# DLRM inference: embedding lookups, pairwise products and a three-layer top network

A Trainium2 kernel in raw Bass, and a series of changes to it. Each change is traced through the code, then its result is given.

The kernel scores 512 samples in T = 4 tiles of 128. For the eight smallest tables the vector and scalar engines build one-hot blocks, and the tensor engine multiplies them with a hi/lo split of each table into PL and PM; the other 18 features are gathered by indirect DMA, transposed through TP[0] and TP[1], and copied into ET. For each tile, products writes Gram blocks into GP, the scalar and vector engines copy them into S, swap rearranges them into z, and pair_transposes, layer1, layer2 and score run the top network through PM and PL. Hand-written counting semaphores order everything: s_tp and s_et guard TP, s_gram, s_sa and s_sv guard GP, and s_z, s_zc, s_l1, s_h1, s_l2 and s_h2 guard PM, PL, zT and h1T.

## The inputs

The reference program's inputs, by name, type and shape:

~~~text
r_dense_features: float32 [512, 128]
ids: int32 [512, 26]
tbl_0: float32 [12500, 128]
tbl_1: float32 [1250, 128]
tbl_2: float32 [125000, 128]
tbl_3: float32 [12500, 128]
tbl_4: float32 [1250, 128]
tbl_5: float32 [1000, 128]
tbl_6: float32 [12500, 128]
tbl_7: float32 [1250, 128]
tbl_8: float32 [1250, 128]
tbl_9: float32 [12500, 128]
tbl_10: float32 [12500, 128]
tbl_11: float32 [1000, 128]
tbl_12: float32 [1000, 128]
tbl_13: float32 [1000, 128]
tbl_14: float32 [1250, 128]
tbl_15: float32 [12500, 128]
tbl_16: float32 [1250, 128]
tbl_17: float32 [12500, 128]
tbl_18: float32 [12500, 128]
tbl_19: float32 [1250, 128]
tbl_20: float32 [1000, 128]
tbl_21: float32 [1250, 128]
tbl_22: float32 [1250, 128]
tbl_23: float32 [1250, 128]
tbl_24: float32 [1000, 128]
tbl_25: float32 [1000, 128]
W_top1: float32 [607, 512]
b_top1: float32 [512]
W_top2: float32 [512, 256]
b_top2: float32 [256]
W_top3: float32 [256, 1]
~~~

## The kernel

This version passes the check below.

~~~python
import concourse.bass as bass
from concourse import mybir
from contextlib import ExitStack
P = 128
F = 26
NF = F + 1
SLOT = 32
T = 4
SH = NF // 2
ROWS = NF + SH
ZF = 9
ZT = NF // ZF
ZP = ZF * SH
QB = 4
TABLE_ROWS = [12500, 1250, 125000, 12500, 1250, 1000, 12500, 1250, 1250, 12500, 12500, 1000, 1000, 1000,
              1250, 12500, 1250, 12500, 12500, 1250, 1000, 1250, 1250, 1250, 1000, 1000]
NP = 8
PICKED = sorted(range(F), key=lambda f: TABLE_ROWS[f])[:NP]
GATHERED = [f for f in range(F) if f not in PICKED]
NGA = len(GATHERED)
SLOTS = GATHERED + [F] + PICKED
OP = 125
CH = [TABLE_ROWS[f] // OP for f in PICKED]
MAXCH = max(CH)
ACT_BLOCKS = 1
BUF = 3
RING = 12
NG = -(-(NGA + 1) // QB)
H1, H2 = 512, 256
def dlrm_kernel(nc, x, ids, ids_picked, tables, w_pairs, w_dense, b1, w2, b2, w3, out):
    fp32, fp32r, i32 = mybir.dt.float32, mybir.dt.float32r, mybir.dt.int32
    ALU, ACT = mybir.AluOpType, mybir.ActivationFunctionType
    with ExitStack() as ctx:
        def sb(name, shape, dt=fp32):
            return ctx.enter_context(nc.sbuf_tensor(name, shape, dt))
        def ps(name, shape):
            return ctx.enter_context(nc.psum_tensor(name, shape, fp32))
        def sem(name):
            return ctx.enter_context(nc.semaphore(name))
        idx = sb("idx", [P, T, F], i32)
        rows = sb("rows", [P, 2, NGA, P])
        idp = sb("idp", [OP, BUF, T, P], i32)
        key = sb("key", [OP, len(set(CH)), MAXCH])
        keyi = sb("keyi", [OP, len(set(CH)), MAXCH], i32)
        raw = sb("raw", [OP, BUF, MAXCH, P])
        hi = sb("hi", [OP, 2, MAXCH, P], fp32r)
        lo = sb("lo", [OP, 2, MAXCH, P], fp32r)
        dist = sb("dist", [OP, T * P])
        hot = sb("hot", [OP, RING, T * P], fp32r)
        dense = sb("dense", [P, T, P])
        ET = sb("ET", [P, T, SLOT, P // SLOT, SLOT])
        xT = sb("xT", [P, T, P])
        S = sb("S", [P, 2, NF, SLOT])
        G = sb("G", [P, ROWS, SLOT])
        z = sb("z", [P, 2, NF, SH])
        zT = sb("zT", [P, 2, ZT, P])
        h1T = sb("h1T", [P, H1 // P, P])
        h2 = sb("h2", [P, H2])
        h2w = sb("h2w", [P, H2])
        y = sb("y", [P, T])
        wp = sb("wp", [P, ZT, H1])
        wd = sb("wd", [P, 2, H1])
        wds = sb("wds", [P, H1])
        w2s = sb("w2s", [P, H1 // P, H2])
        b2s = sb("b2s", [P, H2])
        w3s = sb("w3s", [P, H2])
        zero = sb("zero", [P, P])
        ident = sb("ident", [P, P])
        TP = [ps(f"TP{i}", [P, QB, P]) for i in range(2)]
        GP = [ps(f"GP{i}", [P, 2, 512]) for i in range(2)]
        PL = ps("PL", [P, H1])
        PM = ps("PM", [P, 512])
        s_ids, s_x, s_wp, s_wd, s_w2, s_bw = (sem(n) for n in ("s_ids", "s_x", "s_wp", "s_wd", "s_w2", "s_bw"))
        s_gath = [[sem(f"s_gath{t}_{n}") for n in range(NG)] for t in range(T)]
        s_zero = sem("s_zero")
        s_ident = sem("s_ident")
        s_fill = sem("s_fill")
        s_wds = sem("s_wds")
        s_tp = sem("s_tp")
        s_et = sem("s_et")
        s_key = sem("s_key")
        s_raw = [[sem(f"s_raw{b}"), sem(f"s_idp{b}")] for b in range(BUF)]
        s_hi = sem("s_hi")
        s_lo = sem("s_lo")
        s_hot = [sem("s_hot0"), sem("s_hot1")]
        s_dist = sem("s_dist")
        s_used = sem("s_used")
        s_pc = sem("s_pc")
        s_gram = sem("s_gram")
        s_sa = sem("s_sa")
        s_sv = sem("s_sv")
        s_g = sem("s_g")
        s_zp = sem("s_zp")
        s_z = sem("s_z")
        s_zc = sem("s_zc")
        s_l1 = sem("s_l1")
        s_h1 = sem("s_h1")
        s_l2 = sem("s_l2")
        s_h2 = sem("s_h2")
        s_y = sem("s_y")
        s_out = sem("s_out")
        block = ctx.enter_context(nc.Block())
        PB = [PL, PM]
        def slots(n):
            return range(QB * n, min(QB * n + QB, NGA + 1))
        def used(j):
            return sum(CH[:j])
        def builder(j, c):
            return 0 if c >= CH[j] - ACT_BLOCKS else 1
        def built(e, j, c):
            return sum(len([b for b in range(CH[i]) if builder(i, b) == e and (i < j or b <= c)]) for i in range(j + 1))
        def kind(j):
            return sorted(set(CH)).index(CH[j])
        def banks(t, m):
            first = NG * (t + 1)
            ends = [first + 1, first + 2, first + 3, first + NG] if 0 <= t < T - 1 else [0] * 4
            return range(max(ends[m - 1] if m else first, NP - 1), ends[m])
        def circular():
            return bass.AP(G[:, :, :].tensor, G[:, :, :].offset + SLOT,
                           [list(G[:, :, :].ap[0]), [SLOT + 1, NF], [SLOT, SH]])
        def load_ids(queue, j):
            queue.dma_start(idp[:, j % BUF, :, :].rearrange("k t p -> k (t p)"),
                            ids_picked[j:j + 1, :, :].rearrange("a t p -> a (t p)").to_broadcast([OP, T * P])
                            ).then_inc(s_raw[j % BUF][1], 16)
        @block.sync
        def _(sp):
            sp.dma_start(idx[:, :, :], ids.rearrange("(p t) f -> p t f", t=T)).then_inc(s_ids, 16)
            def load_picked(j):
                if j >= BUF:
                    sp.wait_ge(s_lo, j - BUF + 1)
                sp.dma_start(raw[:, j % BUF, 0:CH[j], :],
                             tables[PICKED[j]].rearrange("(p c) d -> p c d", p=OP)).then_inc(s_raw[j % BUF][0], 16)
                if j >= BUF:
                    for e in range(2):
                        sp.wait_ge(s_hot[e], built(e, j - BUF, CH[j - BUF] - 1))
                if j >= 1:
                    load_ids(sp, j)
            for j in range(BUF):
                load_picked(j)
            sp.dma_start(dense[:, :, :], x.rearrange("(p t) d -> p t d", t=T)).then_inc(s_x, 16)
            sp.dma_start(wd[:, :, :], w_dense.rearrange("a k n -> k a n")).then_inc(s_wd, 16)
            sp.dma_start(wp[0:ZP, :, :], w_pairs.rearrange("i k n -> k i n")).then_inc(s_wp, 16)
            sp.dma_start(wp[ZP:ZP + 1, ZT - 1, :], b1.rearrange("(a n) -> a n", a=1)).then_inc(s_wp, 16)
            sp.dma_start(w2s[:, :, :], w2.rearrange("(c k) n -> k c n", k=P)).then_inc(s_w2, 16)
            sp.dma_start(b2s[:, :], b2.rearrange("(a n) -> a n", a=1).to_broadcast([P, H2])).then_inc(s_bw, 16)
            sp.dma_start(w3s[:, :], w3.rearrange("n a -> a n").to_broadcast([P, H2])).then_inc(s_bw, 16)
            for j in range(BUF, NP):
                load_picked(j)
            sp.wait_ge(s_y, T)
            sp.dma_start(out.rearrange("(p t) a -> p (t a)", t=T), y[:, :]).then_inc(s_out, 16)
            sp.wait_ge(s_out, 16)
        @block.gpsimd
        def _(pool):
            nc.gpsimd.memset(zero[:, :], 0.0).then_inc(s_zero, 1)
            pool.wait_ge(s_zero, 1)
            nc.gpsimd.affine_select(out=ident[:, :], in_=zero[:, :], compare_op=ALU.not_equal, fill=1.0,
                                    base=0, pattern=[[-1, P]], channel_multiplier=1).then_inc(s_ident, 1)
            for k, ch in enumerate(sorted(set(CH))):
                nc.gpsimd.iota(keyi[:, k, :], pattern=[[1, MAXCH]], base=0, channel_multiplier=ch).then_inc(s_key, 1)
            pool.wait_ge(s_ids, 16)
            for t in range(T):
                for k, f in enumerate(GATHERED):
                    if t >= 2 and k % QB == 0:
                        pool.wait_ge(s_tp, NG * (t - 2) + k // QB + 1)
                    pool.indirect_dma_start(
                        out=rows[:, t % 2, k, :], out_offset=None, in_=tables[f],
                        in_offset=bass.IndirectOffsetOnAxis(ap=idx[:, t, f:f + 1], axis=0),
                    ).then_inc(s_gath[t][k // QB], 16)
        def copy_features(eng, copy, i):
            t, n = i // NG, i % NG
            eng.wait_ge(s_tp, i + 1)
            fs = slots(n)
            if fs[-1] == NGA:
                copy(xT[:, t, :], TP[i % 2][:, len(fs) - 1, :])
            copy(ET[:, t, :, :, fs[0]:fs[-1] + 1].rearrange("d r q f -> d f q r"),
                 TP[i % 2][:, 0:len(fs), :].rearrange("d f (q r) -> d f q r", r=SLOT)).then_inc(s_et, 1)
        def copy_products(eng, copy, done, t, m, quadrants):
            if t >= 2 and m == 0:
                eng.wait_ge(s_g, 2 * (t - 1))
            k = 4 * t + m
            eng.wait_ge(s_gram, k + 1)
            for j in quadrants:
                q = slice(SLOT * j, SLOT * (j + 1))
                src = GP[k % 2][q, :, 0:16 * NF].rearrange("p b (r c) -> p b r c", r=4)[:, :, :, NF * j:NF * (j + 1)]
                dst = S[q, t % 2, :, 8 * m:8 * m + 8].rearrange("p g (b r) -> p b r g", b=2)
                last = copy(dst, src)
            last.then_inc(done, 1)
        @block.scalar
        def _(act):
            def copy(dst, src):
                return nc.scalar.activation(dst, src, ACT.Copy)
            def pairs(t):
                act.wait_ge(s_z, t + 1)
                if t == 0:
                    act.wait_ge(s_fill, 1)
                if t >= 2:
                    act.wait_ge(s_l1, t - 1)
                copy(zT[0:ZP, t % 2, :, :], PM[0:ZP, 0:ZT * P].rearrange("k (i p) -> k i p", i=ZT)).then_inc(s_zc, 1)
            def relu1(t):
                act.wait_ge(s_l1, t + 1)
                if t >= 1:
                    act.wait_ge(s_l2, t)
                nc.scalar.activation(h1T[:, :, :].rearrange("k c p -> k (c p)"), PL[:, :], ACT.Relu).then_inc(s_h1, 1)
            def split_hi(j):
                act.wait_ge(s_raw[j % BUF][0], 16 * (j // BUF + 1))
                if j >= 2:
                    act.wait_ge(s_used, used(j - 1))
                copy(hi[:, j % 2, 0:CH[j], :], raw[:, j % BUF, 0:CH[j], :]).then_inc(s_hi, 1)
            def picked(j):
                act.wait_ge(s_used, used(j + 1))
                copy(ET[:, :, :, :, NGA + 1 + j].rearrange("d t r q -> d t q r"),
                     PB[j % 2][:, :].rearrange("d (t q r) -> d t q r", t=T, r=SLOT)).then_inc(s_pc, 1)
            def one_hot(j):
                act.wait_ge(s_raw[j % BUF][1], 16 * (j // BUF + 1))
                if j == 0:
                    act.wait_ge(s_key, len(set(CH)) + 1)
                for c in range(CH[j]):
                    q = used(j) + c
                    if builder(j, c) != 0:
                        continue
                    b = built(0, j, c)
                    if b > 1:
                        act.wait_ge(s_hot[0], b - 1)
                    nc.scalar.activation(dist[:, :], idp[:, j % BUF, :, :].rearrange("k t p -> k (t p)"), ACT.Abs,
                                         bias=key[:, kind(j), c:c + 1], scale=-1.0).then_inc(s_dist, 1)
                    act.wait_ge(s_dist, b)
                    if q >= RING:
                        act.wait_ge(s_used, q - RING + 1)
                    nc.scalar.activation(hot[:, q % RING, :], dist[:, :], ACT.Relu,
                                         bias=1.0, scale=-1.0).then_inc(s_hot[0], 1)
            load_ids(act, 0)
            split_hi(0)
            one_hot(0)
            for j in range(NP):
                if j + 1 < NP:
                    split_hi(j + 1)
                    one_hot(j + 1)
                if j == 0:
                    nc.scalar.memzero(ET[:, :, :, :, NF:SLOT]).then_inc(s_fill, 1)
                if j >= 1:
                    copy_features(act, copy, j - 1)
                picked(j)
            for t in range(T + 1):
                for m in range(4):
                    if t < T:
                        copy_products(act, copy, s_sa, t, m, (0, 1))
                    if t >= 1 and m == 1:
                        pairs(t - 1)
                    if t >= 1 and m == 2:
                        relu1(t - 1)
                    for i in banks(t, m):
                        copy_features(act, copy, i)
        @block.vector
        def _(dve):
            def copy(dst, src):
                return nc.vector.tensor_copy(dst, src)
            def swap(t):
                dve.wait_ge(s_sa, 4 * (t + 1))
                dve.wait_ge(s_sv, 4 * (t + 1))
                if t >= 1:
                    dve.wait_ge(s_zp, t)
                nc.vector.transpose(G[:, 0:NF, :], S[:, t % 2, :, :]).then_inc(s_g, 1)
                nc.vector.transpose(G[:, NF:ROWS, :], S[:, t % 2, 0:SH, :]).then_inc(s_g, 1)
                dve.wait_ge(s_g, 2 * (t + 1))
                if t >= 2:
                    dve.wait_ge(s_z, t - 1)
                copy(z[:, t % 2, :, :], circular()).then_inc(s_zp, 1)
            def score(t):
                dve.wait_ge(s_l2, t + 1)
                if t == 0:
                    dve.wait_ge(s_bw, 32)
                if t >= 1:
                    dve.wait_ge(s_y, t)
                nc.vector.tensor_tensor(h2[:, :], PM[:, 0:H2], b2s[:, :], ALU.add).then_inc(s_h2, 1)
                dve.wait_ge(s_h2, t + 1)
                nc.vector.scalar_tensor_tensor(out=h2w[:, :], in0=h2[:, :], scalar=0.0, in1=w3s[:, :],
                                               op0=ALU.max, op1=ALU.mult,
                                               accum_out=y[:, t:t + 1]).then_inc(s_y, 1)
            def split_lo(j):
                dve.wait_ge(s_hi, j + 1)
                if j >= 2:
                    dve.wait_ge(s_used, used(j - 1))
                nc.vector.tensor_tensor(lo[:, j % 2, 0:CH[j], :], raw[:, j % BUF, 0:CH[j], :],
                                        hi[:, j % 2, 0:CH[j], :].bitcast(fp32), ALU.subtract).then_inc(s_lo, 1)
            def one_hot(j):
                dve.wait_ge(s_raw[j % BUF][1], 16 * (j // BUF + 1))
                for c in range(CH[j]):
                    q = used(j) + c
                    if builder(j, c) != 1:
                        continue
                    if q >= RING:
                        dve.wait_ge(s_used, q - RING + 1)
                    nc.vector.tensor_scalar(hot[:, q % RING, :], idp[:, j % BUF, :, :].rearrange("k t p -> k (t p)"),
                                            key[:, kind(j), c:c + 1], None, ALU.is_equal).then_inc(s_hot[1], 1)
            nc.vector.memset(zT[:, :, :, :], 1.0).then_inc(s_fill, 1)
            dve.wait_ge(s_key, len(set(CH)))
            copy(key[:, :, :], keyi[:, :, :]).then_inc(s_key, 1)
            dve.wait_ge(s_key, len(set(CH)) + 1)
            for j in range(NP):
                one_hot(j)
                split_lo(j)
            dve.wait_ge(s_wd, 16)
            nc.vector.tensor_tensor(wds[:, :], wd[:, 0, :], wd[:, 1, :], ALU.add).then_inc(s_wds, 1)
            for t in range(T + 1):
                if t < T:
                    for m in range(4):
                        copy_products(dve, copy, s_sv, t, m, (2, 3))
                    swap(t)
                if t >= 1:
                    score(t - 1)
        @block.tensor
        def _(pe):
            def look_up(j):
                if j >= 2:
                    pe.wait_ge(s_pc, j - 1)
                for c in range(CH[j]):
                    if c == 0:
                        pe.wait_ge(s_hi, j + 1)
                    pe.wait_ge(s_hot[builder(j, c)], built(builder(j, c), j, c))
                    nc.tensor.matmul(PB[j % 2][:, :], hi[:, j % 2, c, :], hot[:, (used(j) + c) % RING, :],
                                     start=c == 0, stop=False)
                for c in range(CH[j]):
                    if c == 0:
                        pe.wait_ge(s_lo, j + 1)
                    nc.tensor.matmul(PB[j % 2][:, :], lo[:, j % 2, c, :], hot[:, (used(j) + c) % RING, :],
                                     start=False, stop=c == CH[j] - 1).then_inc(s_used, 1)
            def transposes(i):
                t, n = i // NG, i % NG
                fs = slots(n)
                pe.wait_ge(s_gath[t][n], 16 * len([f for f in fs if f < NGA]))
                if i >= 2:
                    pe.wait_ge(s_et, i - 1)
                if i == NG - 1:
                    pe.wait_ge(s_x, 16)
                for k, f in enumerate(fs):
                    src = rows[:, t % 2, f, :] if f < NGA else dense[:, t, :]
                    last = nc.tensor.transpose(TP[i % 2][:, k, :], src, ident[:, :])
                last.then_inc(s_tp, 1)
            def products(t, m):
                if m == 0:
                    pe.wait_ge(s_et, NG * (t + 1))
                    if t == 0:
                        pe.wait_ge(s_pc, NP)
                        pe.wait_ge(s_fill, 2)
                k = 4 * t + m
                if k >= 2:
                    pe.wait_ge(s_sa, k - 1)
                    pe.wait_ge(s_sv, k - 1)
                for r in range(8 * m, 8 * m + 8):
                    four = ET[:, t, r, :, :]
                    c = 4 * NF * (r % 4)
                    last = nc.tensor.matmul(GP[k % 2][:, (r // 4) % 2, c:c + 4 * NF], four, four[:, :, 0:NF],
                                            start=True, stop=True)
                last.then_inc(s_gram, 1)
            def pair_transposes(t):
                pe.wait_ge(s_zp, t + 1)
                if t >= 1:
                    pe.wait_ge(s_h2, t)
                for i in range(ZT):
                    last = nc.tensor.transpose(PM[0:ZP, P * i:P * (i + 1)], z[:, t % 2, ZF * i:ZF * (i + 1), :], ident[:, :])
                last.then_inc(s_z, 1)
            def layer1(t):
                if t == 0:
                    pe.wait_ge(s_wds, 1)
                    pe.wait_ge(s_wp, 32)
                if t >= 1:
                    pe.wait_ge(s_h1, t)
                pe.wait_ge(s_zc, t + 1)
                for n in range(0, H1, P):
                    nc.tensor.matmul(PL[:, n:n + P], wds[:, n:n + P], xT[:, t, :], start=True, stop=False)
                    for i in range(ZT):
                        k = ZP + (i == ZT - 1)
                        last = nc.tensor.matmul(PL[:, n:n + P], wp[0:k, i, n:n + P], zT[0:k, t % 2, i, :],
                                                start=False, stop=i == ZT - 1)
                last.then_inc(s_l1, 1)
            def layer2(t):
                if t == 0:
                    pe.wait_ge(s_w2, 16)
                pe.wait_ge(s_h1, t + 1)
                for c in range(H1 // P):
                    last = nc.tensor.matmul(PM[:, 0:H2], h1T[:, c, :], w2s[:, c, :],
                                            start=c == 0, stop=c == H1 // P - 1)
                last.then_inc(s_l2, 1)
            pe.wait_ge(s_ident, 1)
            for j in range(NP):
                look_up(j)
                if j >= 1:
                    transposes(j - 1)
            for t in range(T + 1):
                for m in range(4):
                    if t < T:
                        products(t, m)
                    if t >= 1 and m == 1:
                        pair_transposes(t - 1)
                    if t >= 1 and m == 2:
                        layer1(t - 1)
                    for i in banks(t, m):
                        transposes(i)
                if t >= 1:
                    layer2(t - 1)
def pair_rows():
    order = []
    for i in range(NF):
        for s in range(1, SH + 1):
            a, b = sorted((SLOTS[i], SLOTS[(i + s) % NF]))
            if b == F:
                order.append(P + a)
            else:
                order.append(P + F + a * F - a * (a + 1) // 2 + b - a - 1)
    return order
def kernel(**inputs):
    import numpy as np
    import concourse.bacc as bacc
    from concourse import mybir as mb
    from concourse.bass_utils import run_bass_kernel_spmd
    w1 = np.asarray(inputs["W_top1"])
    arrays = {name: np.ascontiguousarray(a) for name, a in inputs.items() if name != "W_top1"}
    arrays["w_pairs"] = np.ascontiguousarray(w1[pair_rows()].reshape(ZT, ZP, H1))
    arrays["w_dense"] = np.ascontiguousarray(np.stack([w1[0:P], w1[-P:]]))
    arrays["ids_picked"] = np.ascontiguousarray(arrays["ids"].reshape(P, T, F)[:, :, PICKED].transpose(2, 1, 0))
    nc = bacc.Bacc("TRN2", target_bir_lowering=False, num_devices=1)
    ap = {name: nc.dram_tensor("in_" + name, a.shape, mb.dt.from_np(a.dtype), kind="ExternalInput").ap()
          for name, a in arrays.items()}
    batch = arrays["ids"].shape[0]
    out = nc.dram_tensor("out_0", (batch, 1), mb.dt.float32, kind="ExternalOutput").ap()
    dlrm_kernel(nc, ap["r_dense_features"], ap["ids"], ap["ids_picked"], [ap[f"tbl_{f}"] for f in range(F)],
                ap["w_pairs"], ap["w_dense"], ap["b_top1"], ap["W_top2"], ap["b_top2"], ap["W_top3"], out)
    r = run_bass_kernel_spmd(nc, [{"in_" + name: a for name, a in arrays.items()}], core_ids=[0])
    return r.results[0]["out_0"]
~~~

## The check

Each version is built for the chip and then run in the instruction-level simulator with its race detector on. The run must end, and the outputs must be finite and agree with the reference within bounds. A version can fail by a data race (a PSUM bank conflict among them), a semaphore race, a deadlock, NaN or inf, wrong values, a read of memory that it has not written, or a refusal by the build. The simulator fills memory that was never written with NaN and refuses most reads of bytes that still belong to an earlier tile.

## Change 1, to the kernel above

~~~diff
--- before.py
+++ after.py
@@ -23,6 +23,7 @@
 CH = [TABLE_ROWS[f] // OP for f in PICKED]
 MAXCH = max(CH)
 ACT_BLOCKS = 1
+WARM = 20
 BUF = 3
 RING = 12
 NG = -(-(NGA + 1) // QB)
@@ -113,11 +114,17 @@
             return sorted(set(CH)).index(CH[j])
         def banks(t, m):
             first = NG * (t + 1)
-            ends = [first + 1, first + 2, first + 3, first + NG] if 0 <= t < T - 1 else [0] * 4
+            if not 0 <= t < T - 1:
+                return range(0)
+            ends = [first + 2, first + 4, first + NG, first + NG] if t == 0 else \
+                [first + 1, first + 2, first + 3, first + NG]
             return range(max(ends[m - 1] if m else first, NP - 1), ends[m])
         def circular():
             return bass.AP(G[:, :, :].tensor, G[:, :, :].offset + SLOT,
                            [list(G[:, :, :].ap[0]), [SLOT + 1, NF], [SLOT, SH]])
+        def load_table(queue, j):
+            queue.dma_start(raw[:, j % BUF, 0:CH[j], :],
+                            tables[PICKED[j]].rearrange("(p c) d -> p c d", p=OP)).then_inc(s_raw[j % BUF][0], 16)
         def load_ids(queue, j):
             queue.dma_start(idp[:, j % BUF, :, :].rearrange("k t p -> k (t p)"),
                             ids_picked[j:j + 1, :, :].rearrange("a t p -> a (t p)").to_broadcast([OP, T * P])
@@ -128,13 +135,12 @@
             def load_picked(j):
                 if j >= BUF:
                     sp.wait_ge(s_lo, j - BUF + 1)
-                sp.dma_start(raw[:, j % BUF, 0:CH[j], :],
-                             tables[PICKED[j]].rearrange("(p c) d -> p c d", p=OP)).then_inc(s_raw[j % BUF][0], 16)
+                if j >= 1:
+                    load_table(sp, j)
                 if j >= BUF:
                     for e in range(2):
                         sp.wait_ge(s_hot[e], built(e, j - BUF, CH[j - BUF] - 1))
-                if j >= 1:
-                    load_ids(sp, j)
+                load_ids(sp, j)
             for j in range(BUF):
                 load_picked(j)
             sp.dma_start(dense[:, :, :], x.rearrange("(p t) d -> p t d", t=T)).then_inc(s_x, 16)
@@ -228,7 +234,7 @@
                         act.wait_ge(s_used, q - RING + 1)
                     nc.scalar.activation(hot[:, q % RING, :], dist[:, :], ACT.Relu,
                                          bias=1.0, scale=-1.0).then_inc(s_hot[0], 1)
-            load_ids(act, 0)
+            load_table(act, 0)
             split_hi(0)
             one_hot(0)
             for j in range(NP):
@@ -237,19 +243,20 @@
                     one_hot(j + 1)
                 if j == 0:
                     nc.scalar.memzero(ET[:, :, :, :, NF:SLOT]).then_inc(s_fill, 1)
+                picked(j)
                 if j >= 1:
                     copy_features(act, copy, j - 1)
-                picked(j)
-            for t in range(T + 1):
+            for t in range(T):
                 for m in range(4):
-                    if t < T:
-                        copy_products(act, copy, s_sa, t, m, (0, 1))
+                    copy_products(act, copy, s_sa, t, m, (0, 1))
                     if t >= 1 and m == 1:
                         pairs(t - 1)
-                    if t >= 1 and m == 2:
+                    if t >= 1 and m == (3 if t == T - 1 else 2):
                         relu1(t - 1)
                     for i in banks(t, m):
                         copy_features(act, copy, i)
+            pairs(T - 1)
+            relu1(T - 1)
         @block.vector
         def _(dve):
             def copy(dst, src):
@@ -355,7 +362,7 @@
             def pair_transposes(t):
                 pe.wait_ge(s_zp, t + 1)
                 if t >= 1:
-                    pe.wait_ge(s_h2, t)
+                    pe.wait_ge(s_h2, min(t, T - 2))
                 for i in range(ZT):
                     last = nc.tensor.transpose(PM[0:ZP, P * i:P * (i + 1)], z[:, t % 2, ZF * i:ZF * (i + 1), :], ident[:, :])
                 last.then_inc(s_z, 1)
@@ -376,28 +383,34 @@
             def layer2(t):
                 if t == 0:
                     pe.wait_ge(s_w2, 16)
+                pe.wait_ge(s_zc, min(t + 2, T) if t == T - 2 else t + 1)
                 pe.wait_ge(s_h1, t + 1)
                 for c in range(H1 // P):
                     last = nc.tensor.matmul(PM[:, 0:H2], h1T[:, c, :], w2s[:, c, :],
                                             start=c == 0, stop=c == H1 // P - 1)
                 last.then_inc(s_l2, 1)
             pe.wait_ge(s_ident, 1)
+            for k in range(WARM):
+                nc.tensor.transpose(PL[:, 0:P], ident[:, :], ident[:, :])
             for j in range(NP):
                 look_up(j)
                 if j >= 1:
                     transposes(j - 1)
-            for t in range(T + 1):
+            for t in range(T):
                 for m in range(4):
-                    if t < T:
-                        products(t, m)
+                    products(t, m)
                     if t >= 1 and m == 1:
                         pair_transposes(t - 1)
-                    if t >= 1 and m == 2:
+                    if t >= 1 and m == (3 if t == T - 1 else 2):
                         layer1(t - 1)
                     for i in banks(t, m):
                         transposes(i)
-                if t >= 1:
+                if 1 <= t < T - 1:
                     layer2(t - 1)
+            pair_transposes(T - 1)
+            layer2(T - 2)
+            layer1(T - 1)
+            layer2(T - 1)
 def pair_rows():
     order = []
     for i in range(NF):
~~~

The change adds warm-up transposes into PL, moves table 0's load to the scalar queue, takes feature banks at earlier steps in the first tile, and reorders the end so pair_transposes(T - 1) precedes layer2(T - 2). Two things are to be checked: whether score(T - 2) has read PM before layer2(T - 1) writes it, and whether picked(j) ahead of copy_features leaves no circular wait with the tensor block.

The tensor block ends with `pair_transposes(T - 1)`, `layer2(T - 2)`, `layer1(T - 1)`, `layer2(T - 1)`. With T = 4, `pe.wait_ge(s_h2, min(t, T - 2))` asks for 2, which score(0) and score(1) supply. layer2(2) writes PM[:, 0:256] and raises s_l2 to 3, which releases score(2) to read those columns on the vector engine.

Before layer2(3) writes them again, it waits for s_zc at 4 and s_h1 at 4, both raised by the scalar block. relu1(3) itself waits only for s_l1 at 4 and s_l2 at 3, from the tensor block. The last vector work the tensor block has waited for is the copy in swap(3), through s_zp at 4, and score(2) comes after it. So nothing orders score(2)'s read against layer2(3)'s write in the PM bank, a collision by the Trainium skill's PSUM page.

picked(j) needs look_up(j). Ahead of that, transposes(j - 2) needs s_et at j - 3, and the scalar block has already passed copy_features(j - 2). No circle forms there; the race on PM remains.

Verdict: it fails with a data race.

Result: the version failed with a data race.

~~~text
PsumBankConflict: PSUM bank conflict (core 0): PE WRITE(PM) and the earlier DVE READ(PM) both use PSUM bank 7, partitions 0-31, and nothing orders them: the earlier instruction is DVE instruction #118 and engine PE is only synchronized with DVE instructions through #117. Two engines may not access one 2048-byte PSUM bank within the same 32-partition quadrant at the same time, reads included and whether or not their bytes overlap (here partitions 0-127 on DVE and 0-127 on PE): the bank is one single-ported RAM per partition and the hardware does not arbitrate. On trn2 the NEFF runs to completion and NRT reports TRAINIUM_NC_ERROR_TYPE_PSUM_COLLISION (NRT_EXEC_COMPLETED_WITH_ERR, code 1004), a colliding read can return corrupted data and a colliding Activation or DVE write is mostly dropped; measured for every pairing of a PE write, an Activation read or write and a DVE read or write in one block, clean across quadrants and across banks. Order the two with a semaphore wait, or put them on different banks. (neuron-cc's scheduler fences such pairs, in a pass concourse does not run; Tile serializes the accesses to each PSUM bank.)
[cut]
~~~

## Change 2, to the kernel above

~~~diff
--- before.py
+++ after.py
@@ -113,7 +113,10 @@
             return sorted(set(CH)).index(CH[j])
         def banks(t, m):
             first = NG * (t + 1)
-            ends = [first + 1, first + 2, first + 3, first + NG] if 0 <= t < T - 1 else [0] * 4
+            if not 0 <= t < T - 1:
+                return range(0)
+            ends = [first + 2, first + 4, first + NG, first + NG] if t == 0 else \
+                [first + 1, first + 2, first + 3, first + NG]
             return range(max(ends[m - 1] if m else first, NP - 1), ends[m])
         def circular():
             return bass.AP(G[:, :, :].tensor, G[:, :, :].offset + SLOT,
@@ -250,6 +253,8 @@
                         relu1(t - 1)
                     for i in banks(t, m):
                         copy_features(act, copy, i)
+            pairs(T - 1)
+            relu1(T - 1)
         @block.vector
         def _(dve):
             def copy(dst, src):
@@ -355,7 +360,7 @@
             def pair_transposes(t):
                 pe.wait_ge(s_zp, t + 1)
                 if t >= 1:
-                    pe.wait_ge(s_h2, t)
+                    pe.wait_ge(s_h2, min(t, T - 2))
                 for i in range(ZT):
                     last = nc.tensor.transpose(PM[0:ZP, P * i:P * (i + 1)], z[:, t % 2, ZF * i:ZF * (i + 1), :], ident[:, :])
                 last.then_inc(s_z, 1)
@@ -376,6 +381,9 @@
             def layer2(t):
                 if t == 0:
                     pe.wait_ge(s_w2, 16)
+                pe.wait_ge(s_zc, t + 2 if t == T - 2 else t + 1)
+                if t == T - 1:
+                    pe.wait_ge(s_h2, t)
                 pe.wait_ge(s_h1, t + 1)
                 for c in range(H1 // P):
                     last = nc.tensor.matmul(PM[:, 0:H2], h1T[:, c, :], w2s[:, c, :],
@@ -386,18 +394,21 @@
                 look_up(j)
                 if j >= 1:
                     transposes(j - 1)
-            for t in range(T + 1):
+            for t in range(T):
                 for m in range(4):
-                    if t < T:
-                        products(t, m)
+                    products(t, m)
                     if t >= 1 and m == 1:
                         pair_transposes(t - 1)
-                    if t >= 1 and m == 2:
+                    if t >= 1 and m == (3 if t == T - 1 else 2):
                         layer1(t - 1)
                     for i in banks(t, m):
                         transposes(i)
-                if t >= 1:
+                if 1 <= t < T - 1:
                     layer2(t - 1)
+            pair_transposes(T - 1)
+            layer2(T - 2)
+            layer1(T - 1)
+            layer2(T - 1)
 def pair_rows():
     order = []
     for i in range(NF):
~~~

The change regroups the second tile's feature banks, moves the last pair_transposes ahead of layer2(T - 2) with new waits in layer2, and appends pairs(T - 1) and relu1(T - 1) to the scalar block. Two things are to be checked: whether score(T - 2) has read PM before layer2(T - 1) writes it, and whether every scalar-block access to PM and h1T is ordered against layer2.

In layer2, the line `if t == T - 1:` guards `pe.wait_ge(s_h2, t)`, which asks for 3. s_h2 rises once per score, on the add that reads PM, so score(2) has read the bank before layer2(3) writes it.

The scalar loop is still `for t in range(T + 1):`. At t = 4 it calls pairs(3) and relu1(3), and the appended lines call both again. The first pairs(3) raises s_zc to 4, which layer2(2) awaits, so that read is ordered. The first relu1(3) waits for s_l2 at 3, the same count that releases score(2).

The second pairs(3) finds s_z at 4 and s_l1 past 2, so it reads PM[0:117, 0:384] with nothing ordering it against score(2)'s read of PM[:, 0:256]. The Trainium skill's PSUM page counts two engines reading one bank and quadrant together as a collision. The second relu1(3) also rewrites h1T unordered with layer2(3), but it stands behind that pairs(3), and layer2(3) itself waits for score(2)'s read.

Verdict: it fails with a data race.

Result: the version failed with a data race.

~~~text
PsumBankConflict: PSUM bank conflict (core 0): Activation READ(PM) and the earlier DVE READ(PM) both use PSUM bank 7, partitions 0-31, and nothing orders them: the earlier instruction is DVE instruction #118 and engine Activation is only synchronized with DVE instructions through #117. Two engines may not access one 2048-byte PSUM bank within the same 32-partition quadrant at the same time, reads included and whether or not their bytes overlap (here partitions 0-127 on DVE and 0-116 on Activation): the bank is one single-ported RAM per partition and the hardware does not arbitrate. On trn2 the NEFF runs to completion and NRT reports TRAINIUM_NC_ERROR_TYPE_PSUM_COLLISION (NRT_EXEC_COMPLETED_WITH_ERR, code 1004), a colliding read can return corrupted data and a colliding Activation or DVE write is mostly dropped; measured for every pairing of a PE write, an Activation read or write and a DVE read or write in one block, clean across quadrants and across banks. Order the two with a semaphore wait, or put them on different banks. (neuron-cc's scheduler fences such pairs, in a pass concourse does not run; Tile serializes the accesses to each PSUM bank.)
[cut]
~~~

## Change 3, to the kernel above

~~~diff
--- before.py
+++ after.py
@@ -23,6 +23,7 @@
 CH = [TABLE_ROWS[f] // OP for f in PICKED]
 MAXCH = max(CH)
 ACT_BLOCKS = 1
+WARM = 20
 BUF = 3
 RING = 12
 NG = -(-(NGA + 1) // QB)
@@ -118,6 +119,9 @@
         def circular():
             return bass.AP(G[:, :, :].tensor, G[:, :, :].offset + SLOT,
                            [list(G[:, :, :].ap[0]), [SLOT + 1, NF], [SLOT, SH]])
+        def load_table(queue, j):
+            queue.dma_start(raw[:, j % BUF, 0:CH[j], :],
+                            tables[PICKED[j]].rearrange("(p c) d -> p c d", p=OP)).then_inc(s_raw[j % BUF][0], 16)
         def load_ids(queue, j):
             queue.dma_start(idp[:, j % BUF, :, :].rearrange("k t p -> k (t p)"),
                             ids_picked[j:j + 1, :, :].rearrange("a t p -> a (t p)").to_broadcast([OP, T * P])
@@ -128,13 +132,12 @@
             def load_picked(j):
                 if j >= BUF:
                     sp.wait_ge(s_lo, j - BUF + 1)
-                sp.dma_start(raw[:, j % BUF, 0:CH[j], :],
-                             tables[PICKED[j]].rearrange("(p c) d -> p c d", p=OP)).then_inc(s_raw[j % BUF][0], 16)
+                if j >= 1:
+                    load_table(sp, j)
                 if j >= BUF:
                     for e in range(2):
                         sp.wait_ge(s_hot[e], built(e, j - BUF, CH[j - BUF] - 1))
-                if j >= 1:
-                    load_ids(sp, j)
+                load_ids(sp, j)
             for j in range(BUF):
                 load_picked(j)
             sp.dma_start(dense[:, :, :], x.rearrange("(p t) d -> p t d", t=T)).then_inc(s_x, 16)
@@ -228,7 +231,7 @@
                         act.wait_ge(s_used, q - RING + 1)
                     nc.scalar.activation(hot[:, q % RING, :], dist[:, :], ACT.Relu,
                                          bias=1.0, scale=-1.0).then_inc(s_hot[0], 1)
-            load_ids(act, 0)
+            load_table(act, 0)
             split_hi(0)
             one_hot(0)
             for j in range(NP):
@@ -237,19 +240,20 @@
                     one_hot(j + 1)
                 if j == 0:
                     nc.scalar.memzero(ET[:, :, :, :, NF:SLOT]).then_inc(s_fill, 1)
+                picked(j)
                 if j >= 1:
                     copy_features(act, copy, j - 1)
-                picked(j)
-            for t in range(T + 1):
+            for t in range(T):
                 for m in range(4):
-                    if t < T:
-                        copy_products(act, copy, s_sa, t, m, (0, 1))
+                    copy_products(act, copy, s_sa, t, m, (0, 1))
                     if t >= 1 and m == 1:
                         pairs(t - 1)
-                    if t >= 1 and m == 2:
+                    if t >= 1 and m == (3 if t == T - 1 else 2):
                         relu1(t - 1)
                     for i in banks(t, m):
                         copy_features(act, copy, i)
+            pairs(T - 1)
+            relu1(T - 1)
         @block.vector
         def _(dve):
             def copy(dst, src):
@@ -355,7 +359,7 @@
             def pair_transposes(t):
                 pe.wait_ge(s_zp, t + 1)
                 if t >= 1:
-                    pe.wait_ge(s_h2, t)
+                    pe.wait_ge(s_h2, min(t, T - 2))
                 for i in range(ZT):
                     last = nc.tensor.transpose(PM[0:ZP, P * i:P * (i + 1)], z[:, t % 2, ZF * i:ZF * (i + 1), :], ident[:, :])
                 last.then_inc(s_z, 1)
@@ -376,28 +380,36 @@
             def layer2(t):
                 if t == 0:
                     pe.wait_ge(s_w2, 16)
+                pe.wait_ge(s_zc, t + 2 if t == T - 2 else t + 1)
+                if t == T - 1:
+                    pe.wait_ge(s_h2, t)
                 pe.wait_ge(s_h1, t + 1)
                 for c in range(H1 // P):
                     last = nc.tensor.matmul(PM[:, 0:H2], h1T[:, c, :], w2s[:, c, :],
                                             start=c == 0, stop=c == H1 // P - 1)
                 last.then_inc(s_l2, 1)
             pe.wait_ge(s_ident, 1)
+            for k in range(WARM):
+                nc.tensor.transpose(PL[:, 0:P], ident[:, :], ident[:, :])
             for j in range(NP):
                 look_up(j)
                 if j >= 1:
                     transposes(j - 1)
-            for t in range(T + 1):
+            for t in range(T):
                 for m in range(4):
-                    if t < T:
-                        products(t, m)
+                    products(t, m)
                     if t >= 1 and m == 1:
                         pair_transposes(t - 1)
-                    if t >= 1 and m == 2:
+                    if t >= 1 and m == (3 if t == T - 1 else 2):
                         layer1(t - 1)
                     for i in banks(t, m):
                         transposes(i)
-                if t >= 1:
+                if 1 <= t < T - 1:
                     layer2(t - 1)
+            pair_transposes(T - 1)
+            layer2(T - 2)
+            layer1(T - 1)
+            layer2(T - 1)
 def pair_rows():
     order = []
     for i in range(NF):
~~~

The change adds warm-up transposes into PL, swaps the queues of table 0's first two loads, runs picked(j) before copy_features, and reorders the last layers with new waits in layer2. Two things are to be checked: whether s_zc and s_h2 order every reader of PM before its next writer, and whether relu1(T - 2) and layer1(T - 2) at m == 3 leave no circular wait.

For t = 0 and 1, layer2(t) waits for s_zc at t + 1, and pair_transposes(t + 1) for s_h2 at t + 1, so pairs(t) and score(t) each read PM before its next writer. Next come pair_transposes(2), layer1(2), pair_transposes(3), layer2(2), layer1(3), layer2(3). layer1(2) waits for s_zc at 3 and pair_transposes(3) for s_h2 at 2, which covers pairs(2) and score(1). layer2(2) waits for s_zc at 4, after pairs(3); layer2(3) waits for s_h2 at 3, after score(2). The lookup phase's readers, picked, are covered by s_pc, which look_up and products(0, 0) await. Every reader precedes the next writer.

At t = 3, m == 3, layer1(2) needs s_h1 at 2 and s_zc at 3, from relu1(1) and pairs(2), both earlier in the scalar block. relu1(2) needs s_l1 at 3 from that layer1(2) and s_l2 at 2 from layer2(1). swap(3) needs s_sa at 16, raised by copy_products(3, 3) ahead of relu1(2), so pair_transposes(3) can run. pairs(3) needs only s_z at 4 and s_l1 at 2, and it releases layer2(2). The chain never returns to itself. In the lookup loop, picked(j) needs look_up(j), and the tensor block reaches that with copies and picks that the scalar block issues before picked(j), so the new order adds no circle. The warm-up transposes come before look_up(0) in the same stream, and its first matmul starts PL afresh.

Verdict: it passes the check.

Result: the version passed the check.

## Change 4, on top of change 3

~~~diff
--- before.py
+++ after.py
@@ -114,7 +114,10 @@
             return sorted(set(CH)).index(CH[j])
         def banks(t, m):
             first = NG * (t + 1)
-            ends = [first + 1, first + 2, first + 3, first + NG] if 0 <= t < T - 1 else [0] * 4
+            if not 0 <= t < T - 1:
+                return range(0)
+            ends = [first + 2, first + 4, first + NG, first + NG] if t == 0 else \
+                [first + 1, first + 2, first + 3, first + NG]
             return range(max(ends[m - 1] if m else first, NP - 1), ends[m])
         def circular():
             return bass.AP(G[:, :, :].tensor, G[:, :, :].offset + SLOT,
~~~

The change rewrites banks so that, beside the first tile's products, the second tile's remaining feature banks are transposed and copied at earlier steps, while later tiles keep their schedule. Two things are to be checked: whether the ranges for t == 0 cover each remaining bank exactly once and in order, and whether s_tp and s_et still protect each TP buffer when two banks follow one products call.

NG is 5 and the lookup loop handles banks 0 to 6. For t == 0, first is 5 and ends is [7, 9, 10, 10]. With the lower bound `max(ends[m - 1] if m else first, NP - 1)`, the four ranges are empty, 7 to 8, 9, and empty. Tiles 1 and 2 give 10 to 14 and 15 to 19. Banks 0 to 19 therefore appear once each, ascending, and the scalar and tensor blocks both call banks, so their orders match.

transposes(i) waits for s_et at i - 1, meaning copy_features(i - 2), the last reader of TP[i % 2], is done. copy_features(i) waits for s_tp at i + 1. After products(0, 1), bank 7 needs s_et at 6 and bank 8 needs 7; the lookup loop's seven copies supply both. Neither transpose needs a copy from this step, while copies 7 and 8 need s_tp at 8 and 9, so the pair cannot block itself.

Bank 9 at m == 2 needs s_et at 8, from copy_features(7) one step earlier. products(1, 0) then finds s_et at 10. Both buffers stay protected.

Verdict: it passes the check.

Result: the version passed the check.

## Change 5, on top of change 4

~~~diff
--- before.py
+++ after.py
@@ -392,8 +392,6 @@
                                             start=c == 0, stop=c == H1 // P - 1)
                 last.then_inc(s_l2, 1)
             pe.wait_ge(s_ident, 1)
-            for k in range(WARM):
-                nc.tensor.transpose(PL[:, 0:P], ident[:, :], ident[:, :])
             for j in range(NP):
                 look_up(j)
                 if j >= 1:
~~~

The change deletes the loop of WARM transposes of ident into PL[:, 0:P] that ran before the first look_up, and leaves the constant WARM and the wait on s_ident in place. Two things are to be checked: whether look_up(0) writes all of PL that picked(0) reads without relying on earlier contents, and whether every later use of ident stays ordered after s_ident.

PB[0] is PL, and look_up(0) issues eight hi matmuls and eight lo matmuls into `PB[j % 2][:, :]`. The stationary operand has 128 columns and each hot block has 512, so every matmul covers all 128 partitions and 512 columns, the whole bank. The first carries `start=c == 0`; the Trainium skill's PSUM page states that such a matmul clears the bank's written bits and overwrites. The other fifteen add to that result. picked(0) waits for `used(j + 1)`, which is 8, the last lo matmul, before it reads PL. Nothing it reads depends on what stood in PL earlier.

ident has one writer, the affine_select on gpsimd, which raises s_ident to 1. `pe.wait_ge(s_ident, 1)` still heads the tensor block, ahead of the lookup loop. The remaining readers of ident are transposes and pair_transposes, all later in the same stream, so each follows that wait.

The deleted transposes carried no then_inc, so no semaphore count that any block waits for shifts. WARM is left as a constant that nothing reads.

Verdict: it passes the check.

Result: the version passed the check.
